# Layer-1 unit preparation: earlier query/key projections, packed convolution steps, context transposes on two PSUM banks

A Trainium2 kernel in raw Bass, reviewed for correctness before it was run.

## The reference

~~~python
import numpy as np
import jax
import jax.numpy as jnp
def _softmax(x, axis=-1):
    return jax.nn.softmax(x, axis=axis)
def _gelu(x):
    return jax.nn.gelu(x, approximate=True)
def _silu(x):
    return jax.nn.silu(x)
def _sigmoid(x):
    return jax.nn.sigmoid(x)
def _layernorm(x, axis=-1, eps=1e-05):
    m = jnp.mean(x, axis=axis, keepdims=True)
    v = jnp.var(x, axis=axis, keepdims=True)
    return (x - m) / jnp.sqrt(v + eps)
def _scatter_add(tgt, idx, src, axis=0):
    return tgt.at[idx].add(src)
def _segment_sum(src, seg, n):
    return jax.ops.segment_sum(src, seg, n)
kernel_name = 'mk_prb_d2_jaxref_r4_4eaf77'
def setup_inputs(seed: int=0):
    np.random.seed(seed)
    _w = jnp.asarray
    def _L0_attn_setup():
        import jax, jax.numpy as jnp
        import numpy as np
        NUM_HEADS = 16
        key = jax.random.key(seed)
        k1, k2, k3 = jax.random.split(key, 3)
        B, D, N = (2, 512, 256)
        x = jax.random.normal(k1, (B, D, N), dtype=jnp.float32)
        W_qkv = jax.random.normal(k2, (N, 3 * N), dtype=jnp.float32) * (1.0 / np.sqrt(N))
        b_qkv = jax.random.normal(k3, (3 * N,), dtype=jnp.float32) * 0.01
        return {'x': x, 'W_qkv': W_qkv, 'b_qkv': b_qkv}
    _L0_attn_in = _L0_attn_setup()
    def _L0_ffn_setup():
        import jax, jax.numpy as jnp
        import numpy as np
        E, D, F = (8, 256, 1024)
        B, S = (4, 512)
        def _layernorm(x, g, b, eps=1e-05):
            mu = jnp.mean(x, axis=-1, keepdims=True)
            var = jnp.var(x, axis=-1, keepdims=True)
            return (x - mu) * jax.lax.rsqrt(var + eps) * g + b
        key = jax.random.key(seed)
        ks = jax.random.split(key, 5)
        return {'input_features': jax.random.normal(ks[0], (B, S, D), jnp.float32), 'centroids': jax.random.normal(ks[1], (E, D), jnp.float32) * 0.1, 'ln_g': jnp.ones((E, D), jnp.float32), 'ln_b': jnp.zeros((E, D), jnp.float32), 'w1': jax.random.normal(ks[2], (E, F, D), jnp.float32) * (1.0 / np.sqrt(D).astype(np.float32)), 'b1': jnp.zeros((E, F), jnp.float32), 'w2': jax.random.normal(ks[3], (E, D, F), jnp.float32) * (1.0 / np.sqrt(F).astype(np.float32)), 'b2': jnp.zeros((E, D), jnp.float32)}
    _L0_ffn_in = _L0_ffn_setup()
    def _L1_attn_setup():
        import jax, jax.numpy as jnp
        import numpy as np
        import math
        D_MODEL = 256
        NUM_HEADS = 16
        HEAD_DIM = D_MODEL // NUM_HEADS
        B, S = (2, 512)
        def _causal_attn(q, k, v):
            scale = 1.0 / math.sqrt(q.shape[-1])
            scores = jnp.einsum('bthd,bshd->bhts', q, k) * scale
            t = q.shape[1]
            mask = jnp.tril(jnp.ones((t, t), dtype=bool))
            scores = jnp.where(mask, scores, -jnp.inf)
            attn = jax.nn.softmax(scores, axis=-1)
            return jnp.einsum('bhts,bshd->bthd', attn, v)
        key = jax.random.key(seed)
        ks = jax.random.split(key, 7)
        sc = 0.02
        return {'x': jax.random.normal(ks[0], (B, S, D_MODEL), dtype=jnp.float32), 'Wqkv_w': jax.random.normal(ks[1], (3 * D_MODEL, D_MODEL), dtype=jnp.float32) * sc, 'Wqkv_b': jnp.zeros((3 * D_MODEL,), dtype=jnp.float32), 'conv_w': jax.random.normal(ks[2], (D_MODEL, D_MODEL, 3), dtype=jnp.float32) * sc, 'conv_b': jnp.zeros((D_MODEL,), dtype=jnp.float32), 'out_w': jax.random.normal(ks[3], (D_MODEL, D_MODEL), dtype=jnp.float32) * sc, 'out_b': jnp.zeros((D_MODEL,), dtype=jnp.float32)}
    _L1_attn_in = _L1_attn_setup()
    def _L1_ffn_setup():
        import jax, jax.numpy as jnp
        import numpy as np
        D_MODEL, D_FF, RANK = (256, 1024, 64)
        B, S = (4, 1024)
        key = jax.random.key(seed)
        ks = jax.random.split(key, 7)
        return {'x': jax.random.normal(ks[0], (B, S, D_MODEL), dtype=jnp.float32), 'U1': jax.random.normal(ks[1], (D_MODEL, RANK), dtype=jnp.float32) * 0.02, 'V1': jax.random.normal(ks[2], (RANK, D_FF), dtype=jnp.float32) * 0.02, 'b1': jnp.zeros((D_FF,), dtype=jnp.float32), 'U2': jax.random.normal(ks[3], (D_FF, RANK), dtype=jnp.float32) * 0.02, 'V2': jax.random.normal(ks[4], (RANK, D_MODEL), dtype=jnp.float32) * 0.02, 'b2': jnp.zeros((D_MODEL,), dtype=jnp.float32)}
    _L1_ffn_in = _L1_ffn_setup()
    _d = {'L0_attn_x': _L0_attn_in['x'], 'L0_attn_W_qkv': _L0_attn_in['W_qkv'], 'L0_attn_b_qkv': _L0_attn_in['b_qkv'], 'L0_ffn_centroids': _L0_ffn_in['centroids'], 'L0_ffn_ln_g': _L0_ffn_in['ln_g'], 'L0_ffn_ln_b': _L0_ffn_in['ln_b'], 'L0_ffn_w1': _L0_ffn_in['w1'], 'L0_ffn_b1': _L0_ffn_in['b1'], 'L0_ffn_w2': _L0_ffn_in['w2'], 'L0_ffn_b2': _L0_ffn_in['b2'], 'L1_attn_Wqkv_w': _L1_attn_in['Wqkv_w'], 'L1_attn_Wqkv_b': _L1_attn_in['Wqkv_b'], 'L1_attn_conv_w': _L1_attn_in['conv_w'], 'L1_attn_conv_b': _L1_attn_in['conv_b'], 'L1_attn_out_w': _L1_attn_in['out_w'], 'L1_attn_out_b': _L1_attn_in['out_b'], 'L1_ffn_U1': _L1_ffn_in['U1'], 'L1_ffn_V1': _L1_ffn_in['V1'], 'L1_ffn_b1': _L1_ffn_in['b1'], 'L1_ffn_U2': _L1_ffn_in['U2'], 'L1_ffn_V2': _L1_ffn_in['V2'], 'L1_ffn_b2': _L1_ffn_in['b2']}
    _x0 = _d['L0_attn_x']
    _d['L0_attn_x'] = jax.random.normal(jax.random.fold_in(jax.random.key(seed), 1), (8, 512, 256), dtype=_x0.dtype)
    del _x0
    return _d
def reference(L0_attn_x, L0_attn_W_qkv, L0_attn_b_qkv, L0_ffn_centroids, L0_ffn_ln_g, L0_ffn_ln_b, L0_ffn_w1, L0_ffn_b1, L0_ffn_w2, L0_ffn_b2, L1_attn_Wqkv_w, L1_attn_Wqkv_b, L1_attn_conv_w, L1_attn_conv_b, L1_attn_out_w, L1_attn_out_b, L1_ffn_U1, L1_ffn_V1, L1_ffn_b1, L1_ffn_U2, L1_ffn_V2, L1_ffn_b2):
    def _L0_attn_ref(x, W_qkv, b_qkv):
        import jax, jax.numpy as jnp
        import numpy as np
        NUM_HEADS = 16
        B, D, N = x.shape
        H = NUM_HEADS
        p = N // H
        qkv = (x @ W_qkv + b_qkv).reshape(B, D, 3, H, p).transpose(2, 0, 3, 1, 4)
        q, k, v = (qkv[0], qkv[1], qkv[2])
        scores = jax.nn.softmax(jnp.einsum('bhip,bhjp->bhij', q, k), axis=-1)
        out = jnp.einsum('bhij,bhjp->bhip', scores, v)
        return out.reshape(B, D, N)
    def _L0_ffn_ref(input_features, centroids, ln_g, ln_b, w1, b1, w2, b2):
        import jax, jax.numpy as jnp
        import numpy as np
        E, D, F = (8, 256, 1024)
        B, S = (4, 512)
        def _layernorm(x, g, b, eps=1e-05):
            mu = jnp.mean(x, axis=-1, keepdims=True)
            var = jnp.var(x, axis=-1, keepdims=True)
            return (x - mu) * jax.lax.rsqrt(var + eps) * g + b
        Bf, Sf, Df = input_features.shape
        x = input_features.reshape(-1, Df)
        aff = x @ centroids.T
        assign = jnp.argmax(aff, axis=1)
        order = jnp.argsort(assign)
        xs = x[order]
        es = assign[order]
        alpha = jax.nn.sigmoid(jnp.take_along_axis(aff[order], es[:, None], axis=1))
        nE = centroids.shape[0]
        y = jnp.zeros_like(xs)
        for e in range(nE):
            h = _layernorm(xs, ln_g[e], ln_b[e])
            h = jax.nn.relu(h @ w1[e].T + b1[e])
            ye = xs + h @ w2[e].T + b2[e]
            y = y + jnp.where((es == e)[:, None], ye, 0.0)
        out_sorted = alpha * y + (1.0 - alpha) * xs
        inv = jnp.argsort(order)
        return out_sorted[inv].reshape(Bf, Sf, Df)
    def _L1_attn_ref(x, Wqkv_w, Wqkv_b, conv_w, conv_b, out_w, out_b):
        import jax, jax.numpy as jnp
        import numpy as np
        import math
        D_MODEL = 256
        NUM_HEADS = 16
        HEAD_DIM = D_MODEL // NUM_HEADS
        B, S = (2, 512)
        def _causal_attn(q, k, v):
            scale = 1.0 / math.sqrt(q.shape[-1])
            scores = jnp.einsum('bthd,bshd->bhts', q, k) * scale
            t = q.shape[1]
            mask = jnp.tril(jnp.ones((t, t), dtype=bool))
            scores = jnp.where(mask, scores, -jnp.inf)
            attn = jax.nn.softmax(scores, axis=-1)
            return jnp.einsum('bhts,bshd->bthd', attn, v)
        b, s, d = x.shape
        qkv = x @ Wqkv_w.T + Wqkv_b
        qkv = qkv.reshape(b, s, 3, NUM_HEADS, HEAD_DIM)
        q, k, v = (qkv[:, :, 0], qkv[:, :, 1], qkv[:, :, 2])
        ctx = _causal_attn(q, k, v)
        ctx_c = ctx.reshape(b, s, d).transpose(0, 2, 1)
        conv_out = jax.lax.conv_general_dilated(ctx_c, conv_w, window_strides=(1,), padding=[(1, 1)], dimension_numbers=('NCH', 'OIH', 'NCH')) + conv_b[None, :, None]
        q2 = conv_out.transpose(0, 2, 1).reshape(b, s, NUM_HEADS, HEAD_DIM)
        ctx2 = _causal_attn(q2, k, v)
        out = ctx2.reshape(b, s, d) @ out_w.T + out_b
        return out
    def _L1_ffn_ref(x, U1, V1, b1, U2, V2, b2):
        import jax, jax.numpy as jnp
        import numpy as np
        D_MODEL, D_FF, RANK = (256, 1024, 64)
        B, S = (4, 1024)
        P = jnp.einsum('bsd,dr->bsr', x, U1)
        H = jax.nn.gelu(jnp.einsum('bsr,rf->bsf', P, V1) + b1)
        Q = jnp.einsum('bsf,fr->bsr', H, U2)
        return jnp.einsum('bsr,rd->bsd', Q, V2) + b2
    x = L0_attn_x
    xn = _layernorm(x, axis=-1)
    x = x + _L0_attn_ref(xn, L0_attn_W_qkv, L0_attn_b_qkv) + _L0_ffn_ref(xn, L0_ffn_centroids, L0_ffn_ln_g, L0_ffn_ln_b, L0_ffn_w1, L0_ffn_b1, L0_ffn_w2, L0_ffn_b2)
    xn = _layernorm(x, axis=-1)
    x = x + _L1_attn_ref(xn, L1_attn_Wqkv_w, L1_attn_Wqkv_b, L1_attn_conv_w, L1_attn_conv_b, L1_attn_out_w, L1_attn_out_b) + _L1_ffn_ref(xn, L1_ffn_U1, L1_ffn_V1, L1_ffn_b1, L1_ffn_U2, L1_ffn_V2, L1_ffn_b2)
    return x
_drawn_inputs = setup_inputs
def setup_inputs(seed=0):
    import zlib
    import numpy as np
    out = dict(_drawn_inputs(seed))
    spreads = {'L0_ffn_ln_g': (1.0, 0.2),
     'L0_ffn_ln_b': (0.0, 0.281),
     'L0_ffn_b1': (0.0, 0.277),
     'L0_ffn_b2': (0.0, 0.1),
     'L1_attn_Wqkv_b': (0.0, 0.558),
     'L1_attn_conv_b': (0.0, 0.8),
     'L1_attn_out_b': (0.0, 0.8),
     'L1_ffn_b1': (0.0, 0.8),
     'L1_ffn_b2': (0.0, 0.8)}
    factors = {'L0_attn_b_qkv': 7.923,
     'L1_attn_Wqkv_w': 8.0,
     'L1_attn_conv_w': 8.0,
     'L1_attn_out_w': 3.492,
     'L1_ffn_U1': 8.0,
     'L1_ffn_V1': 8.0,
     'L1_ffn_U2': 8.0,
     'L1_ffn_V2': 8.0}
    for name, (base, spread) in spreads.items():
        noise = np.random.default_rng([zlib.crc32(name.encode()), seed]).standard_normal(out[name].shape)
        drawn = base * np.exp(spread * noise) if base else spread * noise
        out[name] = jnp.asarray(drawn.astype(out[name].dtype))
    for name, factor in factors.items():
        out[name] = (out[name] * factor).astype(out[name].dtype)
    return out
~~~

## The kernel before

This version passed the check below.

Parts that the change does not touch are left out, as marked.

~~~python
import concourse.bass as bass
from concourse import mybir
from contextlib import ExitStack
F32 = mybir.dt.float32
BF = mybir.dt.bfloat16
I32 = mybir.dt.int32
U32 = mybir.dt.uint32
ALU = mybir.AluOpType
ACT = mybir.ActivationFunctionType
AX = mybir.AxisListType
NB = 8
NT = 32
NE = 8
TM = 39
EPS = 1e-5
NEG = -(2.0 ** 127)
DOWN = dict(base=0, pattern=[[-1, 128]], channel_multiplier=1)
QP, KP = (0, 0, 0, 1, 1, 2), (0, 1, 2, 0, 1, 0)
class Waits:
    def __init__(self, engine):
        self.engine = engine
        self.passed = {}
# ... lines 23 to 44 left out
NUM = {(u.kind, u.b, u.c): u.n for u in UNITS0 + UNITS1}
QK = {}
# ... lines 47 to 49 left out
VN = {}
# ... lines 51 to 53 left out
BEFORE_K = {}
# ... lines 55 to 70 left out
GROUPS = ((0,), (1, 2, 3), (4, 5, 6, 7))
GROUP = {_b: _i for _i, _g in enumerate(GROUPS) for _b in _g}
# ... lines 73 to 79 left out
TOPS = {}
# ... lines 81 to 186 left out
class Memory:
    def __init__(self, nc, ctx):
        def sb(name, shape, dt=F32):
            return ctx.enter_context(nc.sbuf_tensor("t_" + name, shape, dt))
        def ps(name):
            return ctx.enter_context(nc.psum_tensor("p_" + name, [128, 512], F32))
# ... lines 193 to 208 left out
        self.PV = ps("PV")
        self.MB = [ps("Ma"), ps("Mb"), self.S1[2]]
        self.ident = sb("ident", [128, 128])
        self.WQ = sb("WQ", [128, 2, 768])
# ... lines 213 to 224 left out
        NM = sb("NM", [128, 3080])
# ... lines 226 to 228 left out
        self.h0b = NM[:, 2048:3072].rearrange("p (k n) -> p k n", k=4)
        self.cT = NM[:, 2048:3076].rearrange("p (c n) -> p c n", c=2)
        self.xTb = sb("xTb", [128, 2, 512])
        self.AF = sb("AF", [128, NT, NE])
# ... lines 233 to 244 left out
        self.ks = nc.dram_tensor("ks", (16, 128, 3, 512), BF).ap()
        self.h0d = nc.dram_tensor("h0d", (4096, 256), F32).ap()
        self.ysd = nc.dram_tensor("ysd", (TM * 128, 256), F32).ap()
        self.idd = nc.dram_tensor("idd", (TM * 128, 1), I32).ap()
        self.xTd = nc.dram_tensor("xTd", (NB, 128, 2, 512), F32).ap()
        self.hTd = nc.dram_tensor("hTd", (TM, 128, 2, 128), F32).ap()
# ... lines 251 to 324 left out
class Signals:
    def __init__(self, nc, ctx):
        def sem(name):
            return ctx.enter_context(nc.semaphore(name))
# ... lines 329 to 380 left out
        self.oT_mm, self.ctx_done = sem("oT_mm"), sem("ctx_done")
        self.ct_mm, self.ct_done = sem("ct_mm"), sem("ct_done")
        self.ft_mm, self.ft_done = sem("ft_mm"), sem("ft_done")
        self.out_mm, self.out_add, self.d_out = sem("out_mm"), sem("out_add"), sem("d_out")
        self.v_own, self.g_own = sem("v_own"), sem("g_own")
class Engine:
    def __init__(self, nc, engine, memory, signals, counts):
# ... lines 388 to 392 left out
        self.banks = 0
        if engine is not None:
            self.e = Waits(engine)
            self.begin()
        program(self)
        if engine is not None:
            self.end()
    def begin(self): pass
# ... lines 401 to 480 left out
    def scatter(self):
        return steps(32)
    def experts(self, p):
        self.experts_begin(p)
        self.fetch(p, 0)
        self.fetch(p, 1)
        yield
        yield from self.lead(p, 0)
        yield from self.rise(p, 0)
        yield from self.lead(p, 1)
        if p == 0:
            self.fetch(p, 2)
        for t in range(TM):
            ahead = t + 3 - p
            if ahead < TM:
                self.fetch(p, ahead)
            self.turn(p, t, self.bank())
            yield
            if t + 1 < TM:
                yield from self.rise(p, t + 1)
            if t + 2 < TM:
                yield from self.lead(p, t + 2)
            i = self.bank()
            for h in range(2):
                self.down(p, t, h, i)
                yield
    def lead(self, p, t):
        if p == 0:
            self.head(t, self.bank())
            yield
    def rise(self, p, t):
        i = self.bank()
        for c in range(2):
            self.up(p, t, c, i)
            yield
    def experts_begin(self, p): pass
    def fetch(self, p, t): pass
    def head(self, t, i): pass
    def up(self, p, t, c, i): pass
    def turn(self, p, t, i): pass
    def down(self, p, t, h, i): pass
    def maxp(self, u):
        return self.maxima(u) if u.causal else self.maxp0(u)
    def maxp0(self, u):
        return steps(s1_uses(u))
    def maxima(self, u):
        for g in range(2):
            for qb, js in packs_of(u):
                self.top(u, g, qb, js)
                next(self.chain, None)
                yield
            self.chain = self.shift(u, g)
        if u.n == 47:
            yield from self.chain
    def shift(self, u, g):
        yield
        yield
        self.turn_m(u, g)
        self.split_m(u, g)
        yield
        self.rows(u, g)
        yield
    def top(self, u, g, qb, js): pass
    def turn_m(self, u, g): pass
    def split_m(self, u, g): pass
    def rows(self, u, g): pass
    def gathers(self, b):
        return steps(4)
    def joined(self, b):
        return steps(18)
    def near(self, b):
        return steps(4)
    def far(self, b):
        return steps(8)
    def tail(self, b):
        return steps(4)
    def ones_rows(self, b):
        return steps(2 if b < 4 else 0)
    def pre1(self, u):
        if u.kind == 1:
            yield from steps(3)
            self.part(u, 0, 0)
            yield
            self.part(u, 0, 1)
            yield
            self.high1(u, 0)
            yield
            self.rest(u, 0)
            self.part(u, 1, 0)
            yield
            self.part(u, 1, 1)
            yield
            self.fan1(u, 0)
            self.high1(u, 1)
            yield
            self.rest(u, 1)
            yield
            yield
            self.fan1(u, 1)
            yield
            for k in range(4):
                self.part(u, 2, k)
                yield
                yield
            self.values(u)
            return
        soon = u.c or u.b not in (0, NB - 1)
        yield from steps(3 if u.c else 1 if soon else 6)
        if u.c == 0:
            for c in range(2):
                self.turn_c(u, c)
                yield
                self.keep_c(u, c)
                yield
        for i in range(6):
            self.convolve(u, i)
            if i == 3:
                self.fan1(u, 1)
            if soon or i % 2:
                yield
        self.high1(u, 0)
        yield
        self.rest(u, 0)
        yield
        self.fan1(u, 0)
        yield
    def part(self, u, z, k): pass
    def high1(self, u, z): pass
    def rest(self, u, z): pass
    def fan1(self, u, z): pass
    def values(self, u): pass
    def turn_c(self, u, c): pass
    def keep_c(self, u, c): pass
    def convolve(self, u, i): pass
    def fin1(self, u):
        if u.kind != 2 or u.c != 1:
            return
        yield from steps(6)
        for c in range(2):
            self.turn_f(u, c)
            yield
            self.keep_f(u, c)
            yield
        yield from steps(4)
        for h in range(2):
            self.out(u, h)
            yield
            self.add_out(u, h)
            yield
        self.store(u)
    def turn_f(self, u, c): pass
    def keep_f(self, u, c): pass
    def out(self, u, h): pass
    def add_out(self, u, h): pass
    def store(self, u): pass
    def expp(self, u):
        if u.causal:
            yield from self.exponentials(u)
            return
        for g in range(2):
            for kb in range(4):
                for j0 in range(4):
                    self.scores(u, g, kb, j0, 1, 0)
                    if self.late is not None and j0 >= 1:
                        yield from self.finish()
                    yield
                self.late = (u, g, kb)
        if u.n == 15:
            yield from self.finish()
    def exponentials(self, u):
        for g in range(2):
            for kb in range(4):
                n0 = 128 * kb
                per = (1, 1, 2, 4)[kb]
                for j0 in range(0, 4, per):
                    self.scores(u, g, kb, j0, per, n0)
                    self.products()
                    yield
                self.due.append([2, u, g, kb])
        if u.n == 47:
            for _ in range(8):
                self.products()
                yield
    def products(self):
        for d in self.due:
            d[0] -= 1
        while self.due and self.due[0][0] == 0:
            _, u, g, kb = self.due.pop(0)
            self.product(u, g, kb)
            if kb == 3:
                self.closing = self.close1(u, g)
        next(self.closing, None)
    def close1(self, u, g):
        yield
        self.copy_o(u, g)
        yield
        yield
        self.turn_o(u, g)
        yield
        self.divide(u, g)
        yield
    def copy_o(self, u, g): pass
    def turn_o(self, u, g): pass
    def divide(self, u, g): pass
# ... lines 685 to 694 left out
class TensorE(Engine):
    def begin(self):
        self.mfree = [None, None, None]
        self.s1 = self.s2 = 0
        self.regs = {}
    def mbank(self, i, sem, value):
        if self.mfree[i] is not None:
            self.e.wait_ge(*self.mfree[i])
        self.mfree[i] = (sem, value)
        return self.m.MB[i]
    def turn4(self, bank, src, c):
        for k in range(4):
# ... lines 707 to 709 left out
    def turn_x(self, b, c, i):
        e, m, s = self.e, self.m, self.s
        M = self.mbank(i, s.xT_done, 2 * b + c + 1)
# ... lines 713 to 715 left out
    def affinity(self, b, i):
        e, m, s = self.e, self.m, self.s
        M = self.mbank(i, s.af_done, b + 1)
# ... lines 719 to 726 left out
    def project0(self, u, z, i):
# ... lines 728 to 733 left out
        if z < 2:
            M = self.mbank(i, s.rr_done, QK[u.n, z])
            self.query_key(u, z, m.xTb, M)
        else:
            M = self.mbank(i, s.v_done, VN[0, u.b, u.c])
# ... lines 739 to 797 left out
    def scores(self, u, g, kb, j0, per, n0):
# ... lines 799 to 807 left out
        for z in range(per):
            h = 4 * g + j0 + z
            t = self.nc.tensor.matmul(bank[:, z, :], ka[0:99, h, kb * 128:(kb + 1) * 128], qa[0:99, h, n0:512],
                                      start=True, stop=not u.causal)
            if u.causal:
                e.wait_ge(s.masks, 6)
# ... lines 814 to 829 left out
    def turn_o(self, u, g):
        e, m, s = self.e, self.m, self.s
        M = self.mbank(1, s.ctx_done, 2 * (u.n - 16) + g + 1)
# ... lines 833 to 836 left out
    def routing(self):
        e, m, s = self.e, self.m, self.s
        yield from steps(8)
        M = self.mbank(self.route_bank, s.counts, 1)
# ... lines 841 to 850 left out
    def head(self, t, i):
        e, m, s = self.e, self.m, self.s
        self.regs[t] = self.raw.value_load(m.texp[0:1, t:t + 1], min_val=0, max_val=NE - 1)
        M = self.mbank(i, s.hT_done, t + 1)
# ... lines 855 to 859 left out
    def up(self, p, t, c, i):
        e, m, s = self.e, self.m, self.s
        n = p * TM + t
        if c == 0:
            if p:
                self.regs[t] = self.raw.value_load(m.texp[0:1, t:t + 1], min_val=0, max_val=NE - 1)
            self.mbank(i, s.up_done, n + 1)
            if p == 0:
                e.wait_ge(s.hT_done, t + 1)
            else:
                e.wait_ge(s.d_ht[t % 2], 16 * (t // 2 + 1))
        z = self.nc.tensor.matmul(m.MB[i][:, :], m.hT[t % 2][:, c, :],
                                  m.W1[:, bass.ds(self.regs[t], 1), c, :], start=(c == 0), stop=(c == 1))
        if c == 1:
            z.then_inc(s.up_mm, 1)
    def turn(self, p, t, i):
        e, m, s = self.e, self.m, self.s
        n = p * TM + t
        M = self.mbank(i, s.turn_done, n + 1)
# ... lines 879 to 883 left out
    def down(self, p, t, h, i):
        e, m, s = self.e, self.m, self.s
        n = p * TM + t
        if h == 0:
            self.mbank(i, s.y_done, n + 1)
            e.wait_ge(s.turn_done, n + 1)
        M = m.MB[i]
# ... lines 891 to 907 left out
    def near(self, b):
        e, m, s = self.e, self.m, self.s
        for c in range(2):
            M = self.mbank(0, s.nT_done, 2 * b + c + 1)
            e.wait_ge(s.xn_done, NB + b + 1)
            self.turn4(M, m.XN[b % 2], c).then_inc(s.nT_mm, 1)
            yield
        M = self.mbank(0, s.p_res, b + 1)
        e.wait_ge(s.nT_done, 2 * b + 2)
        e.wait_ge(s.d_l1, 144)
        for cc in range(2):
            t = self.nc.tensor.matmul(M[:, :], m.U1[:, cc, :], m.XT[:, cc, 512 * b:512 * b + 512],
                                      start=(cc == 0), stop=(cc == 1))
        t.then_inc(s.p_mm, 1)
        yield
        yield
    def far(self, b):
        e, m, s = self.e, self.m, self.s
        p = m.PT[b % 2]
        e.wait_ge(s.p_lo, b + 1)
        e.wait_ge(s.p_dup, b + 1)
        e.wait_ge(s.v1_parts, 1)
        for f in range(8):
            k = 8 * b + f
            if k >= 3:
                e.wait_ge(s.gelu, k - 2)
            for z, (vv, pp) in enumerate(((m.VA, 0), (m.VA, 1), (m.VB, 2))):
                t = self.nc.tensor.matmul(m.hb[k % 3][:, :], vv[:, f * 128:(f + 1) * 128], p[:, pp, :],
                                          start=(z == 0), stop=(z == 2))
            t.then_inc(s.v1_mm, 1)
            if f % 2 == 1 and f >= 3:
                self.second(b, f - 3)
                self.second(b, f - 2)
            yield
    def second(self, b, f):
        e, m, s = self.e, self.m, self.s
        k, h = 8 * b + f, f % 2
        e.wait_ge(s.gelu, k + 1)
        if f < 2 and b >= 2:
            e.wait_ge(s.qs_done, b - 1)
        self.nc.tensor.matmul(m.qb[b % 2][64 * h:64 * h + 64, :], m.U2[:, f, :], m.HT[k % 4],
                              start=(f < 2), stop=(f >= 6), skip_group_check=True).then_inc(s.u2_mm, 1)
    def tail(self, b):
        e, m, s = self.e, self.m, self.s
        self.second(b, 6)
        self.second(b, 7)
        yield
        yield
        for h in range(2):
            M = self.mbank(1, s.y2_add, 2 * b + h + 1)
            e.wait_ge(s.qs_done, b + 1)
            for k in range(2):
                t = self.nc.tensor.matmul(
                    M[:, k * 256:(k + 1) * 256], m.QS[b % 2][:, (2 * h + k) * 128:(2 * h + k + 1) * 128], m.V2,
                    start=True, stop=True)
            t.then_inc(s.y2_mm, 1)
            yield
    def part(self, u, z, k):
        e, m, s, b = self.e, self.m, self.s, u.b
        xT = m.XT[:, :, 512 * b:512 * b + 512]
        i = bank_of(u, z)
        if k == 0:
            e.wait_ge(s.d_l2, 96)
            e.wait_ge(s.nT_done, 2 * b + 2)
            self.mbank(i, *((s.rr_done, QK[u.n, z]) if z < 2 else (s.v_done, VN[1, b, u.c])))
        M = m.MB[i]
        if z < 2:
            off = 256 * z + 128 * u.c
            t = self.nc.tensor.matmul(M[:, :], m.WQ[:, k, off:off + 128], xT[:, k, :], start=(k == 0), stop=(k == 1))
            if k == 1:
                t.then_inc(s.qk_mm, 1)
        else:
            off = 512 + 128 * u.c
            for cc in range(2):
                t = self.nc.tensor.matmul(
                    M[:, k * 128:(k + 1) * 128], xT[:, cc, k * 128:(k + 1) * 128], m.WQ[:, cc, off:off + 128],
                    start=(cc == 0), stop=(cc == 1))
            if k == 3:
                t.then_inc(s.v_mm, 1)
    def turn_c(self, u, c):
        e, m, s, b = self.e, self.m, self.s, u.b
        M = self.mbank(0, s.ct_done, 2 * b + c + 1)
        e.wait_ge(s.ctx_done, 2 * (NUM[1, b, 1] - 16) + 2)
        self.turn4(M, m.CTX[b % 2], c).then_inc(s.ct_mm, 1)
    def convolve(self, u, i):
        e, m, s, b, c = self.e, self.m, self.s, u.b, u.c
        if i == 0:
            self.mbank(0, s.rr_done, QK[u.n, 0])
            e.wait_ge(s.ct_done, 2 * b + 2)
            e.wait_ge(s.pads, 1)
        k, cc = i // 2, i % 2
        t = self.nc.tensor.matmul(m.MB[0][:, :], m.CW[:, i, c * 128:c * 128 + 128], m.cT[:, cc, k:k + 512],
                                  start=(i == 0), stop=(i == 5))
        if i == 5:
            t.then_inc(s.qk_mm, 1)
    def layer1_init(self):
        e, s = self.e, self.s
        e.wait_ge(s.gelu, 64)
        e.wait_ge(s.qs_done, NB)
    def turn_f(self, u, c):
        e, m, s, b = self.e, self.m, self.s, u.b
        M = self.mbank(1, s.ft_done, 2 * b + c + 1)
        e.wait_ge(s.ctx_done, 2 * (u.n - 16) + 2)
        self.turn4(M, m.CTX[2], c).then_inc(s.ft_mm, 1)
    def out(self, u, h):
        e, m, s, b = self.e, self.m, self.s, u.b
        M = self.mbank(0, s.out_add, 2 * b + h + 1)
        e.wait_ge(s.ft_done, 2 * b + 2)
        for k in range(2):
            for cc in range(2):
                t = self.nc.tensor.matmul(
                    M[:, k * 256:(k + 1) * 256], m.c2T[:, cc, (2 * h + k) * 128:(2 * h + k + 1) * 128],
                    m.OW[:, cc, :], start=(cc == 0), stop=(cc == 1))
        t.then_inc(s.out_mm, 1)
class VectorE(Engine):
    def begin(self):
        nc, e, m, s = self.nc, self.e, self.m, self.s
        self.own = 0
        self.s1 = 0
        self.rstds = 0
        nc.vector.memset(m.bt, 0.0).then_inc(s.b_zero, 1)
        for ka in m.KA:
            nc.vector.memset(ka[96:99, :, :], 1.0)
        for t in m.V0:
            nc.vector.memset(t[:, :, :, 16:17], 1.0)
        nc.vector.memset(m.PV[:, :], 0.0).then_inc(s.att_ready, 1)
    def mark(self, instruction):
        instruction.then_inc(self.s.v_own, 1)
        self.own += 1
        return self.own
    def moments(self, t):
        m = self.m
        a = self.mark(self.nc.vector.bn_stats(m.sts[:, t, :], m.X[:, t, :]))
        self.e.wait_ge(self.s.v_own, a)
        return self.mark(self.nc.vector.bn_aggr(m.mv[:, t, :], m.sts[:, t, :]))
    def stats(self, b, k):
        self.e.wait_ge(self.s.d_x[b], 16)
        self.last = self.moments(4 * b + k)
    def seed0(self, i, j):
        nc, e, m, s, mark = self.nc, self.e, self.m, self.s, self.mark
        lo, hi = 4 * GROUPS[i][0], 4 * GROUPS[i][-1] + 4
        nu, w, y = m.nu[:, lo:hi], m.nt[:, lo:hi], (m.rs, m.rs2)[j][:, lo:hi]
        if j == 0:
            e.wait_ge(s.v_own, self.last)
            a = mark(nc.vector.tensor_scalar(nu, m.mv[:, lo:hi, 1], EPS, None, ALU.add))
            e.wait_ge(s.v_own, a)
        else:
            e.wait_ge(s.nu0, i + 1)
        a = mark(nc.vector.tensor_scalar(w.bitcast(I32), nu.bitcast(I32), 1, None, ALU.arith_shift_right))
        e.wait_ge(s.v_own, a)
        nc.vector.tensor_scalar(y.bitcast(I32), w.bitcast(I32), -1.0, 1597463007.0,
                                ALU.mult, ALU.add).then_inc(s.seed0[j], 1)
    def normal(self, b, k):
        e, m, s, t = self.e, self.m, self.s, 4 * b + k
        e.wait_ge(s.rstd0[0], GROUP[b] + 1)
        if b >= 2:
            e.wait_ge(s.xT_mm, 2 * b - 2)
        x = self.nc.vector.tensor_scalar(m.xn[b % 2][:, k, :], m.X[:, t, :], m.mv[:, t, 0:1], m.rs[:, t:t + 1],
                                         ALU.subtract, ALU.mult)
        if k == 3:
            x.then_inc(s.xn_done, 1)
    def affinity(self, b, i):
        m, s = self.m, self.s
        self.e.wait_ge(s.af_mm, b + 1)
        self.nc.vector.tensor_copy(m.AF[:, 4 * b:4 * b + 4, :],
                                   m.MB[i][:, 0:32].rearrange("p (k e) -> p k e", k=4)).then_inc(s.af_done, 1)
    def seed(self, var, y, lo, hi, after):
        nc, e, m, s = self.nc, self.e, self.m, self.s
# ... lines 1076 to 1112 left out
    def project0(self, u, z, i):
        m = self.m
        if z < 2:
            self.residue(u, z, m.MB[i], m.BQK[:, 2 * z + u.c:2 * z + u.c + 1])
        else:
            self.value(u, m.MB[i])
    def value(self, u, bank):
        nc, e, m, s, c = self.nc, self.e, self.m, self.s, u.c
# ... lines 1121 to 1152 left out
    def split_m(self, u, g):
        nc, e, m, s = self.nc, self.e, self.m, self.s
        k, self.s1 = self.s1, self.s1 + 1
        M = m.S1[s1_bank(k)]
# ... lines 1157 to 1185 left out
    def divide(self, u, g):
        nc, e, m, s = self.nc, self.e, self.m, self.s
        i = 2 * (u.n - 16) + g
        mo = m.MB[1][:, :].rearrange("p (k j d) -> p k j d", k=4, j=4)
        e.wait_ge(s.oT_mm, i + 1)
        e.wait_ge(s.ctx_done, i)
# ... lines 1192 to 1219 left out
    def routing(self):
# ... lines 1221 to 1255 left out
        e.wait_ge(s.count_mm, 1)
        a1 = mark(v.tensor_copy(flat(m.wi), m.MB[self.route_bank][:, 0:256]))
        v.tensor_copy(flat(m.tot), m.MB[self.route_bank][:, 256:512]).then_inc(s.counts, 1)
        e.wait_ge(s.counts, 1)
        yield
# ... lines 1261 to 1352 left out
    def head(self, t, i):
# ... lines 1354 to 1360 left out
        for c in range(2):
            y = nc.vector.tensor_scalar(
                m.hT[t % 2][:, c, :], m.MB[i][:, c * 128:(c + 1) * 128],
                m.GB[:, bass.ds(r, 1), c:c + 1], m.GB[:, bass.ds(r, 1), 2 + c:3 + c], ALU.mult, ALU.add)
        y.then_inc(s.hT_done, 1)
# ... lines 1366 to 1382 left out
    def ffn_parts(self):
# ... lines 1384 to 1402 left out
        e.wait_ge(s.d_ya[1], 16 * 19)
        v.memset(m.cT[:, :, 0:1], 0.0)
        v.memset(m.cT[:, :, 513:514], 0.0).then_inc(s.pads, 1)
    def near(self, b):
        nc, e, m, s = self.nc, self.e, self.m, self.s
# ... lines 1408 to 1411 left out
        if b:
            e.wait_ge(s.p_lo, b)
        nc.vector.tensor_tensor(m.Pr, m.MB[0][:, :], p[:, 0, :], ALU.subtract).then_inc(s.p_res, 1)
        yield
        e.wait_ge(s.p_res, b + 1)
# ... lines 1417 to 1422 left out
    def tail(self, b):
# ... lines 1424 to 1426 left out
        for h in range(2):
            tg = m.X[:, 4 * b + 2 * h:4 * b + 2 * h + 2, :]
            e.wait_ge(s.y2_mm, 2 * b + h + 1)
            e.wait_ge(s.xn_done, NB + b + 1)
            nc.vector.tensor_tensor(tg, tg, m.MB[1][:, :].rearrange("p (k n) -> p k n", k=2),
                                    ALU.add).then_inc(s.y2_add, 1)
            yield
# ... lines 1434 to 1446 left out
    def rest(self, u, z):
        m, c = self.m, u.c
        if u.kind == 1:
            self.residue(u, z, m.MB[bank_of(u, z)], m.BQK[:, 2 * z + c:2 * z + c + 1])
        else:
            self.residue(u, z, m.MB[0], m.CB[:, c:c + 1])
    def values(self, u):
        self.value(u, self.m.MB[bank_of(u, 2)])
    def add_out(self, u, h):
        nc, e, m, s, b = self.nc, self.e, self.m, self.s, u.b
        tg = m.X[:, 4 * b + 2 * h:4 * b + 2 * h + 2, :]
        e.wait_ge(s.out_mm, 2 * b + h + 1)
        e.wait_ge(s.x2_base, b + 1)
        nc.vector.tensor_tensor(tg, tg, m.MB[0][:, :].rearrange("p (k n) -> p k n", k=2),
                                ALU.add).then_inc(s.out_add, 1)
class ScalarE(Engine):
    def begin(self):
        self.s2 = 0
    def turn_x(self, b, c, i):
# ... lines 1466 to 1471 left out
        if b >= 2:
            e.wait_ge(s.d_xT, 16 * (b - 1))
        self.nc.scalar.copy(m.xTb[:, c, :], m.MB[i][:, :]).then_inc(s.xT_done, 1)
        if b and c:
            e.wait_ge(s.xT_done, 2 * b + 2)
# ... lines 1477 to 1496 left out
    def project0(self, u, z, i):
        m = self.m
        if z < 2:
            self.high(u, z, m.MB[i], m.BQK[:, 2 * z + u.c:2 * z + u.c + 1])
    def load_w(self, p, x, z):
        e, m, s = self.e, self.m, self.s
# ... lines 1503 to 1511 left out
    def high(self, u, z, bank, bias):
        nc, e, m, s = self.nc, self.e, self.m, self.s
        e.wait_ge(s.qk_mm, QK[u.n, z])
        before = BEFORE_K[u.n] if z else (UNITS0 + UNITS1)[u.n - 1] if u.n else None
        if before is not None:
            e.wait_ge(s.d_f[z][before.buf], 96 * before.fill)
            if z and before.kind == 1:
# ... lines 1519 to 1538 left out
    def copy_o(self, u, g):
# ... lines 1540 to 1542 left out
        e.wait_ge(s.oT_mm, i - 32)
        nc.scalar.copy(m.O[:, :], m.PV[:, :]).then_inc(s.pv_read, 1)
    def rows(self, u, g):
        e, m, s = self.e, self.m, self.s
# ... lines 1547 to 1560 left out
        e.wait_ge(s.tex, 1)
        e.wait_ge(s.d_h0, 16 * NB)
        e.wait_ge(s.d_b1, 16)
        if p == 0:
            self.regs = {}
    def up(self, p, t, c, i):
        e, m, s, n = self.e, self.m, self.s, p * TM + t
        if c == 0:
            return
        self.regs[t] = self.raw.value_load(m.texp[0:1, t:t + 1], min_val=0, max_val=NE - 1)
        e.wait_ge(s.up_mm, n + 1)
        if n >= 2:
            e.wait_ge(s.turn_mm, n - 1)
        self.nc.scalar.copy(m.AA[n % 2], m.MB[i][:, :]).then_inc(s.up_done, 1)
    def turn(self, p, t, i):
        e, m, s, n = self.e, self.m, self.s, p * TM + t
        e.wait_ge(s.turn_mm, n + 1)
        if n:
            e.wait_ge(s.y_mm, n)
        for k in range(4):
            x = self.nc.scalar.activation(
                m.AT[:, k, :], m.MB[i][:, k * 128:(k + 1) * 128], ACT.Relu,
                bias=m.B1T[:, bass.ds(self.regs[t], 1), 4 * p + k:4 * p + k + 1])
        x.then_inc(s.turn_done, 1)
    def down(self, p, t, h, i):
        e, m, s, n = self.e, self.m, self.s, p * TM + t
        if h == 0:
            return
        e.wait_ge(s.y_mm, n + 1)
        if n >= 2:
            sems, before = (s.d_y, n - 2) if n - 2 < TM else (s.d_ya, n - 2 - TM)
            e.wait_ge(sems[before % 2], 16 * (before // 2 + 1))
        self.nc.scalar.copy(m.Y[n % 2], m.MB[i][:, 0:256]).then_inc(s.y_done, 1)
    def ffn_begin(self):
        self.e.wait_ge(self.s.pv_mm, 128)
    def near(self, b):
        nc, e, m, s = self.nc, self.e, self.m, self.s
        p = m.PT[b % 2]
        for c in range(2):
            e.wait_ge(s.nT_mm, 2 * b + c + 1)
            nc.scalar.copy(m.XT[:, c, 512 * b:512 * b + 512], m.MB[0][:, :]).then_inc(s.nT_done, 1)
            yield
        e.wait_ge(s.p_mm, b + 1)
        if b >= 2:
            e.wait_ge(s.v1_mm, 8 * b - 8)
        nc.scalar.copy(p[:, 0, :], m.MB[0][:, :]).then_inc(s.p_hi, 1)
        yield
        yield
        e.wait_ge(s.p_hi, b + 1)
        nc.scalar.copy(p[64:128, 2, :], p[64:128, 0, :]).then_inc(s.p_dup, 1)
    def far(self, b):
        nc, e, m, s = self.nc, self.e, self.m, self.s
        for f in range(8):
            k = 8 * b + f
            e.wait_ge(s.v1_mm, k + 1)
            if k >= 4:
                e.wait_ge(s.u2_mm, k - 3)
            nc.scalar.activation(m.HT[k % 4], m.hb[k % 3][:, :], ACT.Gelu_apprx_tanh,
                                 bias=m.FBI[:, f:f + 1]).then_inc(s.gelu, 1)
            yield
    def tail(self, b):
        e, m, s = self.e, self.m, self.s
        e.wait_ge(s.u2_mm, 8 * b + 8)
        if b >= 2:
            e.wait_ge(s.y2_mm, 2 * b - 2)
        self.nc.scalar.copy(m.QS[b % 2], m.qb[b % 2][:, :]).then_inc(s.qs_done, 1)
        yield from steps(4)
    def high1(self, u, z):
        m, c = self.m, u.c
        self.e.wait_ge(self.s.d_l2, 96)
        if u.kind == 1:
            self.high(u, z, m.MB[bank_of(u, z)], m.BQK[:, 2 * z + c:2 * z + c + 1])
        else:
            self.high(u, z, m.MB[0], m.CB[:, c:c + 1])
    def keep_c(self, u, c):
        e, m, s, b = self.e, self.m, self.s, u.b
        e.wait_ge(s.ct_mm, 2 * b + c + 1)
        e.wait_ge(s.pads, 1)
        if b:
            e.wait_ge(s.qk_mm, QK[NUM[2, b - 1, 1], 0])
        self.nc.scalar.copy(m.cT[:, c, 1:513], m.MB[0][:, :]).then_inc(s.ct_done, 1)
    def keep_f(self, u, c):
        e, m, s, b = self.e, self.m, self.s, u.b
        e.wait_ge(s.ft_mm, 2 * b + c + 1)
        if b:
            e.wait_ge(s.out_mm, 2 * b)
        self.nc.scalar.copy(m.c2T[:, c, :], m.MB[1][:, :]).then_inc(s.ft_done, 1)
class GpSimdE(Engine):
    def begin(self):
        g, e, m, s = self.nc.gpsimd, self.e, self.m, self.s
        self.own = 0
        self.rstds = 0
        self.idle = set()
        g.memset(m.ident[:, :], 0.0).then_inc(s.consts, 1)
        e.wait_ge(s.consts, 1)
        g.affine_select(out=m.ident[:, :], in_=m.ident[:, :], compare_op=ALU.not_equal, fill=1.0,
                        **DOWN).then_inc(s.consts, 1)
        for t, pattern, cm in ((m.io8, [[1, NE]], 0), (m.ioT, [[1, TM]], 0), (m.tok, [[128, NT]], 1)):
            g.iota(t[:, :], pattern=pattern, base=0, channel_multiplier=cm,
                   allow_small_or_imprecise_dtypes=True).then_inc(s.consts, 1)
        g.memset(m.z39[:, :], 0).then_inc(s.consts, 1)
        g.iota(m.pid[:, :], pattern=[[0, 1]], base=0, channel_multiplier=1,
               allow_small_or_imprecise_dtypes=True).then_inc(s.consts, 1)
    def mark(self, instruction):
        instruction.then_inc(self.s.g_own, 1)
        self.own += 1
        return self.own
    def iterate(self, y, nu, w, w2):
        g, e, s = self.nc.gpsimd, self.e, self.s
        for i in range(3):
            a = self.mark(g.tensor_tensor(w, y, y, ALU.mult))
            e.wait_ge(s.g_own, a)
            a = self.mark(g.tensor_tensor(w2, w, nu, ALU.mult))
            e.wait_ge(s.g_own, a)
            a = self.mark(g.tensor_scalar(w, w2, -0.5, 1.5, ALU.mult, ALU.add))
            e.wait_ge(s.g_own, a)
            x = g.tensor_tensor(y, y, w, ALU.mult)
            if i < 2:
                e.wait_ge(s.g_own, self.mark(x))
            yield x
    def newton(self, y, lo, hi):
        e, m, s = self.e, self.m, self.s
        yield from steps(3)
        self.rstds += 1
        e.wait_ge(s.seed, self.rstds)
        for i, x in enumerate(self.iterate(y, m.nu[:, lo:hi], m.nt[:, lo:hi], m.nw[:, lo:hi])):
            if i == 2:
                x.then_inc(s.rstd, 1)
            yield
    def newton0(self, i, j):
        g, e, m, s = self.nc.gpsimd, self.e, self.m, self.s
        lo, hi = 4 * GROUPS[i][0], 4 * GROUPS[i][-1] + 4
        nu, w, w2, rs, rs2 = m.nu[:, lo:hi], m.nt[:, lo:hi], m.nw[:, lo:hi], m.rs[:, lo:hi], m.rs2[:, lo:hi]
        e.wait_ge(s.seed0[j], i + 1)
        for x in self.iterate((rs, rs2)[j], nu, w, w2):
            pass
        if j == 0:
            x.then_inc(s.rstd0[0], 1)
            e.wait_ge(s.rstd0[0], i + 1)
            self.mark(g.tensor_scalar(m.rsb[:, lo:hi], rs, 1.0, None, ALU.add))
            a = self.mark(g.tensor_tensor(w, m.mv[:, lo:hi, 0], rs, ALU.mult))
            b = self.mark(g.tensor_tensor(w2, rs, rs, ALU.mult))
            e.wait_ge(s.g_own, a)
            self.mark(g.tensor_scalar(m.bsb[:, lo:hi], w, -1.0, None, ALU.mult))
            e.wait_ge(s.g_own, b)
            a = self.mark(g.tensor_tensor(w2, w2, m.mv[:, lo:hi, 1], ALU.mult))
            e.wait_ge(s.g_own, a)
            g.tensor_scalar(nu, w2, EPS, None, ALU.add).then_inc(s.nu0, 1)
        else:
            e.wait_ge(s.g_own, self.mark(x))
            self.mark(g.tensor_tensor(m.rsa[:, lo:hi], rs, rs2, ALU.mult))
            g.tensor_tensor(m.bsa[:, lo:hi], m.bsb[:, lo:hi], rs2, ALU.mult).then_inc(s.rstd0[1], 1)
    def project0(self, u, z, i):
        if z < 2:
            self.low(u, z)
    def low(self, u, z):
        g, e, m, s = self.nc.gpsimd, self.e, self.m, self.s
        i = QK[u.n, z]
        e.wait_ge(s.rr_done, i)
        g.tensor_copy(m.spl[:, z, 1, :], m.rr[:, :]).then_inc(s.mid_done, 1)
        e.wait_ge(s.mid_done, i)
# ... lines 1722 to 1759 left out
    def down(self, p, t, h, i):
        e, m, s, n = self.e, self.m, self.s, p * TM + t
        if p == 0 or h == 0:
            return
        e.wait_ge(s.y_done, n + 1)
# ... lines 1765 to 1810 left out
class SyncE(Engine):
# ... lines 1812 to 1841 left out
    def fan(self, u, z):
        e, m, s = self.e, self.m, self.s
        if u.kind < 2 or z == 0:
            e.wait_ge(s.lo_done, QK[u.n, z])
            to, parts = ((m.QA[u.buf], QP), (m.KA[u.buf], KP))[z]
# ... lines 1847 to 1854 left out
        elif u.n >= 3:
            e.wait_ge(s.pv_mm, 8 * (u.n - 2))
        for j, part in enumerate(of):
            self.start(to[16 * j:16 * j + 16, :, :], part, s.d_f[z][u.buf])
        if u.kind == 1 and z == 1:
            self.start(m.ks[2 * u.b + u.c], m.spl[:, 1, :, :], s.d_ks)
# ... lines 1861 to 1893 left out
    def ffn_begin(self):
# ... lines 1895 to 1903 left out
        for view, src in ((m.WQ[:], m.wqkv1), (m.BQK[:], m.bqk1), (m.BV[:], row(m.bv1)), (m.CW, m.convw),
                          (m.OW, m.outw), (m.CB[:], m.convb)):
            self.start(view, src, s.d_l2)
    def fan1(self, u, z):
        self.fan(u, z)
    def store(self, u):
# ... lines 1910 to 1914 left out
COUNTS = []
# ... lines 1916 to 1941 left out
_ARGS = ["x", "wqkv0", "bqk0", "bv0", "cent", "gb", "w1", "b1", "w2", "b2", "wqkv1", "bqk1", "bv1", "convw", "convb",
         "outw", "outb", "u1", "v1", "fb1", "u2", "v2", "fb2"]
def kernel(**inputs):
# ... lines 1945 to 1982 left out
    for name in _ARGS:
        arrays[f"in_{name}"] = np.ascontiguousarray(a[name])
        args.append(nc.dram_tensor(f"in_{name}", a[name].shape, F32, kind="ExternalInput").ap())
    args.append(nc.dram_tensor("out", (4096, 256), F32, kind="ExternalOutput").ap())
# ... lines 1987 to 1990 left out
~~~

## The change

The change starts the preparation of most layer-1 units at the beginning of the unit's window, so that the split queries and keys reach their attention buffers sooner. For first-attention units the key projection overlaps the splitting of the query, and the idle steps move ahead of the value projection. For convolution units the two context transposes use banks 0 and 1, so that one is copied out while the other is produced. The first half's convolution matmuls are issued two per step.

~~~diff
--- before.py
+++ after.py
@@ -557,51 +557,52 @@
     def ones_rows(self, b):
         return steps(2 if b < 4 else 0)
     def pre1(self, u):
         if u.kind == 1:
+            self.part(u, 0, 0)
+            yield
+            self.part(u, 0, 1)
+            yield
+            self.high1(u, 0)
+            self.part(u, 1, 0)
+            yield
+            self.rest(u, 0)
+            self.part(u, 1, 1)
+            yield
+            self.high1(u, 1)
+            yield
+            self.rest(u, 1)
+            self.fan1(u, 0)
+            yield
+            yield
+            self.fan1(u, 1)
             yield from steps(3)
-            self.part(u, 0, 0)
-            yield
-            self.part(u, 0, 1)
-            yield
-            self.high1(u, 0)
-            yield
-            self.rest(u, 0)
-            self.part(u, 1, 0)
-            yield
-            self.part(u, 1, 1)
-            yield
-            self.fan1(u, 0)
-            self.high1(u, 1)
-            yield
-            self.rest(u, 1)
-            yield
-            yield
-            self.fan1(u, 1)
-            yield
             for k in range(4):
                 self.part(u, 2, k)
                 yield
                 yield
             self.values(u)
             return
-        soon = u.c or u.b not in (0, NB - 1)
-        yield from steps(3 if u.c else 1 if soon else 6)
         if u.c == 0:
-            for c in range(2):
-                self.turn_c(u, c)
-                yield
-                self.keep_c(u, c)
-                yield
+            if u.b in (0, NB - 1):
+                yield from steps(6)
+            self.turn_c(u, 0)
+            yield
+            self.keep_c(u, 0)
+            self.turn_c(u, 1)
+            yield
+            self.keep_c(u, 1)
+            yield
         for i in range(6):
             self.convolve(u, i)
-            if i == 3:
+            if i == 4:
                 self.fan1(u, 1)
-            if soon or i % 2:
+            if u.c or i % 2:
                 yield
         self.high1(u, 0)
         yield
         self.rest(u, 0)
+        yield
         yield
         self.fan1(u, 0)
         yield
     def part(self, u, z, k): pass
@@ -985,9 +986,9 @@
             if k == 3:
                 t.then_inc(s.v_mm, 1)
     def turn_c(self, u, c):
         e, m, s, b = self.e, self.m, self.s, u.b
-        M = self.mbank(0, s.ct_done, 2 * b + c + 1)
+        M = self.mbank(c, s.ct_done, 2 * b + c + 1)
         e.wait_ge(s.ctx_done, 2 * (NUM[1, b, 1] - 16) + 2)
         self.turn4(M, m.CTX[b % 2], c).then_inc(s.ct_mm, 1)
     def convolve(self, u, i):
         e, m, s, b, c = self.e, self.m, self.s, u.b, u.c
@@ -1637,9 +1638,9 @@
         e.wait_ge(s.ct_mm, 2 * b + c + 1)
         e.wait_ge(s.pads, 1)
         if b:
             e.wait_ge(s.qk_mm, QK[NUM[2, b - 1, 1], 0])
-        self.nc.scalar.copy(m.cT[:, c, 1:513], m.MB[0][:, :]).then_inc(s.ct_done, 1)
+        self.nc.scalar.copy(m.cT[:, c, 1:513], m.MB[c][:, :]).then_inc(s.ct_done, 1)
     def keep_f(self, u, c):
         e, m, s, b = self.e, self.m, self.s, u.b
         e.wait_ge(s.ft_mm, 2 * b + c + 1)
         if b:
~~~

## The check

The check is the build for the chip, then a run in the instruction-level simulator with its race detector on. The run must end, and the outputs must be finite and agree with the reference within bounds. The ways it can end:

A. it passes
B. a data race: two accesses to the same memory (SBUF, PSUM or DRAM) that nothing orders, a PSUM bank conflict among them
C. a semaphore race: a wait that different increments can meet, or an increment or clear that is not ordered with a wait and can change what the wait sees
D. deadlock or hang: instructions wait on each other for ever, whether the build finds the cycle, the simulator stops, or the run times out
E. NaN or inf turns up in an output or on the way
F. wrong values: finite, but they differ from the reference by more than the check allows
G. a read of memory that was never written or still holds another tile's data, or an access out of bounds
H. the build refuses the kernel: no space, an operand or instruction that the hardware rules do not allow, or a check of the builder such as low-precision accumulation
I. the chip stops the program with an error

## The review, before the run

All engines follow one generator program, and each emits its own instructions in that order. A PE wait is safe when its release comes earlier in the program. If the release comes later, the releasing engine must be able to reach it without needing PE. `mbank` records only the last user's release.

**Context transposes.** `turn_c` and `keep_c` both moved to `MB[c]`, and `ct_done` still rises once per copy, c=0 then c=1. Convolution waits `ct_done, 2*b+2` before reading `cT`. `keep_c` still waits for the previous batch's last convolution before overwriting `cT`. This is safe.

**Bank 1 around `turn_c`.** Each half has 4+4+2+1 = 11 score steps, so a window has 22. The product delay of 2 and `close1` put the previous unit's second-half `turn_o` at step 4 and its `divide` at step 5. The current unit's first-half pair falls at 15 and 16. Middle batches hold bank 1 for `turn_c` during steps 1–2. Batches 0 and 7 hold it during steps 7–8, after the 6 retained idle steps. `turn_f` uses steps 6–9, in windows that appear to prepare a middle batch's c=0 unit. There is no overlap.

**Bank 0 in convolution units.** For a middle c=0 unit, convolution is at steps 3–5, `high1` at 6 and `rest` at 7. `out` comes at 14–17. This is safe.

**Fan-out.** SyncE waits explicitly on `lo_done`, and on `pv_mm` for buffer reuse. The fans of one unit keep their mutual order, so `d_f` and `d_ks` thresholds meet the same increments. Moving `fan1(u,1)` from i==3 to i==4 is harmless.

**Numerics and shapes.** Matmul operands, start/stop flags and accumulation order are unchanged. The six convolution matmuls still form one group on bank 0. No new uninitialised read appears.

**Kind-1 projections: the least trusted place.** `bank_of` is not shown, but the old schedule constrains it.
- z=0 held its bank from step 3 to 6, across `turn_o` at 4.
- z=2 held its bank from step 12 to 20, across `turn_o` at 15.
- On bank 1 either would have blocked PE, so both are most likely on bank 0.
- z=1 held its bank from step 6 to 9, starting just after `divide` at 5. That fits bank 1.

The new timetable puts `part(u,1,0)` at step 2, `part(u,1,1)` at 3, `high1(u,1)` at 4 and `rest(u,1)` at 5. The z=1 bank is therefore owned from step 2 until `rr_done` at step 5.

If that bank is 1, `turn_o` at step 4 executes `self.mbank(1, s.ctx_done, ...)`. It then waits for `rr_done` of z=1, which VectorE emits only in step 5.

VectorE also handles a `top` in every step: the 1+2+4+4 = 11 packs per half fill all 22 steps. Those reductions presumably wait for PE's matmul of the same step. If maxima precede preparation, VectorE stops at step 5's `top`, whose matmul stands behind the blocked `turn_o`. If `expp` precedes maxima, VectorE already stops at step 4's `top`. `divide` at step 5 needs `turn_o` as well. Only the order preparation, maxima, exponentials lets `rest(u,1)` run and free PE.

If z=1 is instead on bank 0, it is worse. `part(u,1,0)` at step 2 would wait for `rest(u,0)` at step 3, with a `top` between them under either order.

The old leading `steps(3)` moved z=1 past the step 4–5 use of bank 1. No visible line replaces that protection. The hidden step order or a third bank could still save it. Units 16 and 17 also run before the steady windows, and a `tail` on bank 1 alongside them would be exposed in the same way.

A race is less likely than a hang, because every claim that the change moves still goes through `mbank` and every release is a completion semaphore.

Chances: A 0.36, B 0.03, C 0.02, D 0.55, E 0.01, F 0.01, G 0.01, H 0.01, I 0.00.

Forecast: D

## The result

The version deadlocked.

~~~text
DeadlockException: Deadlock detected!
simulate(): machine quiescent with 54 timeline(s) still parked — deadlock:
  core 0 I-19002: parked on SemWait { wait: SyncWait { sync_type: semaphore, id: 224, ant_name: Some("y2_mm"), wait_mode: sem_ge_imm, wait_value: Some(10), wait_reg: None }, receive_overhead_ns: 7 }
  core 0 I-19004: parked on DeviceAcquire { device: Engine { engine: DVE, component: WAIT_STAGE }, role: OTHER, parts: DeviceParts { mask: 65535, mode: 0 } }
  core 0 I-26953: parked on SemWait { wait: SyncWait { sync_type: semaphore, id: 220, ant_name: Some("v1_mm"), wait_mode: sem_ge_imm, wait_value: Some(44), wait_reg: None }, receive_overhead_ns: 8 }
  core 0 I-26955: parked on DeviceAcquire { device: Engine { engine: Activation, component: WAIT_STAGE }, role: OTHER, parts: DeviceParts { mask: 65535, mode: 0 } }
  core 0 I-30277: parked on SemWait { wait: SyncWait { sync_type: semaphore, id: 139, ant_name: Some("rr_done"), wait_mode: sem_ge_imm, wait_value: Some(33), wait_reg: None }, receive_overhead_ns: 35 }
  core 0 I-30279: parked on DeviceAcquire { device: Engine { engine: Pool, component: WAIT_STAGE }, role: OTHER, parts: DeviceParts { mask: 65535, mode: 0 } }
  core 0 I-30281: parked on DeviceAcquire { device: Engine { engine: Pool, component: WAIT_STAGE }, role: OTHER, parts: DeviceParts { mask: 65535, mode: 0 } }
  core 0 I-30283: parked on DeviceAcquire { device: Engine { engine: Pool, component: WAIT_STAGE }, role: OTHER, parts: DeviceParts { mask: 65535, mode: 0 } }
  core 0 I-30285: parked on DeviceAcquire { device: Engine { engine: Pool, component: WAIT_STAGE }, role: OTHER, parts: DeviceParts { mask: 65535, mode: 0 } }
  core 0 I-30287: parked on DeviceAcquire { device: Engine { engine: Pool, component: WAIT_STAGE }, role: OTHER, parts: DeviceParts { mask: 65535, mode: 0 } }
  core 0 I-30289: parked on DeviceAcquire { device: Engine { engine: Pool, component: WAIT_STAGE }, role: OTHER, parts: DeviceParts { mask: 65535, mode: 0 } }
  core 0 I-30291: parked on DeviceAcquire { device: Engine { engine: Pool, component: WAIT_STAGE }, role: OTHER, parts: DeviceParts { mask: 65535, mode: 0 } }
  core 0 I-30293: parked on DeviceAcquire { device: Engine { engine: Pool, component: WAIT_STAGE }, role: OTHER, parts: DeviceParts { mask: 65535, mode: 0 } }
  core 0 I-30299: parked on DeviceAcquire { device: Engine { engine: Pool, component: ISSUE_QUEUE }, role: OTHER, parts: DeviceParts { mask: 65535, mode: 0 } }
  core 0 I-31185: parked on SemWait { wait: SyncWait { 
~~~

## The repair

A later version passed the same check. Against the failing version:

~~~diff
--- before.py
+++ after.py
@@ -82,19 +82,19 @@
 for _u in UNITS0:
     for _g in range(2):
         TOPS[_u.n, _g] = _n + len(packs_of(_u))
         _n += len(packs_of(_u)) + 1
 for _u in UNITS1:
     for _g in range(2):
         _n += len(packs_of(_u))
         TOPS[_u.n, _g] = _n + 2 * (_u.n - 16) + _g
 def bank_of(u, z):
-    return 2 if u.n < 18 else (0, 1, 0)[z]
+    return 2 if u.n < 18 else (1, 0, 0)[z]
 def interleave(lanes):
     live = [True] * len(lanes)
     k = 0
     while any(live):
         for z, (g, every) in enumerate(lanes):
             if live[z] and k % every == 0:
                 try:
                     next(g)
                 except StopIteration:
@@ -557,21 +557,24 @@
     def ones_rows(self, b):
         return steps(2 if b < 4 else 0)
     def pre1(self, u):
         if u.kind == 1:
             self.part(u, 0, 0)
             yield
             self.part(u, 0, 1)
             yield
             self.high1(u, 0)
-            self.part(u, 1, 0)
+            if u.n >= 18:
+                self.part(u, 1, 0)
             yield
             self.rest(u, 0)
+            if u.n < 18:
+                self.part(u, 1, 0)
             self.part(u, 1, 1)
             yield
             self.high1(u, 1)
             yield
             self.rest(u, 1)
             self.fan1(u, 0)
             yield
             yield
             self.fan1(u, 1)
~~~

## Which parts matter

Each of these was run through the same check:

- only the part of the repair at lines 91 to 91 (from `return 2 if u.n < 18 else (0, 1, 0)[z]`) of the failing version: deadlocked, as before
- only the part of the repair at lines 566 to 569 (from `self.part(u, 1, 0)`) of the failing version: deadlocked, as before

## Why

The repair's diff prints the hidden rule: `return 2 if u.n < 18 else (0, 1, 0)[z]`. Units 16 and 17 keep queries, keys and values all on bank 2. Later units put the keys on bank 1. The new order breaks both arrangements, in different ways.

**Units 16 and 17: the reported hang.** The changed code issues `self.high1(u, 0)`, then `self.part(u, 1, 0)`, then yields, and only then reaches `self.rest(u, 0)`. On TensorE, `part(u, 0, 0)` has recorded `(s.rr_done, QK[u.n, 0])` as bank 2's release. `part(u, 1, 0)` claims bank 2 again, so it waits for that value. VectorE produces the value in `rest(u, 0)`, one step later in the code, after instructions of other lanes.

The message fits with unit 16:
- `rr_done` 33 is the first residue after layer 0, whose 16 units give two each. GpSimd waits for it, as `low` does.
- DVE waits for `y2_mm` 10 = 2·4 + 1 + 1, which is `tail(4)`, h=1.
- ACT waits for `v1_mm` 44 = 8·5 + 3 + 1, which is `far(5)`, f=3.

DVE has passed its wait for 9, so TensorE stopped between the two halves of `tail(4)`. In code order the sequence is:
1. TensorE's claim in `part(u, 1, 0)`, which waits.
2. The `tail(4)`, h=1 matmuls on TensorE and their wait on VectorE.
3. VectorE's `rest(u, 0)`, which holds the release.

TensorE waits for (3). VectorE stands at (2), before (3), waiting for matmuls that stand behind (1). The visible waits on TensorE's own path through `tail(4)`, h=1 and `far(5)`, f=3 are already met: ACT has passed gelu 43, and `y2_add` 9 precedes DVE's parked wait. TensorE's own entry lies beyond the cut in the message.

**Units from 18 on.** Keys claim bank 1 at step 2 and release it through `rest(u, 1)` at step 5. If the windows are aligned, the previous unit's `turn_o` claims bank 1 at step 4 and then waits for `rr_done` of the keys. A cycle closes if VectorE needs work that TensorE issues behind that wait before it reaches the step 5 residue; the visible lines do not show which work that is.

**The repair.** The `u.n < 18` guard moves the early unit's `part(u, 1, 0)` behind `rest(u, 0)`, so the release again precedes the claim in code order. That cures the first hang. `(1, 0, 0)[z]` puts queries on bank 1 for steps 0 to 3, finished before `turn_o` at step 4 if the windows are aligned. Keys take bank 0. That cures the second.

The runs show that neither part suffices. With only the bank swap, units 16 and 17 are unchanged. With only the reordering, a deadlock that turns on the banks of units from 18 on remains, because those are the only units that the swap touches. The guard changes ordering and the swap changes ownership; no check is loosened.

The context transposes on `MB[c]`, the packed convolution, the moved `fan1` calls and the moved or removed idle steps stay in the passing version.

Not settled: where the run with only the reordering stopped, which wait closes the second cycle, and the exact alignment of the windows.

## On a chip

It would hang on a chip too: by the code and the parked waits, TensorE and VectorE each wait on a semaphore whose increment stands behind the other's wait, and nothing there depends on the simulator. The Trainium skill's page "Debugging Trainium Hangs" lists an unsatisfiable set of semaphore waits as a cause of hangs, which end in an execution timeout. No chip run is shown.

## The review in hindsight

The letter was right. The deciding step also held: from the old timetable the review inferred that z=1 sits on bank 1, and it saw `part(u,1,0)` at step 2 and `rest(u,1)` at step 5 straddle `turn_o` at step 4. The printed `(0, 1, 0)[z]` confirms the banks, and the swap that the repair needs is consistent with that cycle.

It did not place the reported hang correctly. The parked waits and the printed mapping point to unit 16, on bank 2. The review held the needed argument, "`part(u,1,0)` at step 2 would wait for `rest(u,0)` at step 3", but tied it to bank 0. It then wrote that "a third bank could still save it". The argument holds for any bank that z=0 and z=1 share. `mbank` keeps one release per index, and `part` claims at k == 0 whatever the index is, so a shared third bank is exposed in the same way. The mapping itself was among the lines left out.

It did flag units 16 and 17 beside a `tail`, and DVE stopped in `tail(4)`. The reason it gave, bank 1, was not the one.

## What to carry to other kernels

When one program order drives several in-order engines, list each bank claim beside the previous owner's release that it waits for. A claim that comes earlier in the code than that release is safe only if the releasing engine can reach that release without anything queued behind the claim.
Repeat the check for every case of the bank mapping, start-up units included. Here two cases failed for different reasons, and repairing either alone still deadlocked.
When idle steps before a claim are removed, recompute the steps over which the bank is held and compare them with every other lane that uses it.
